# A change to a kernel

A Trainium2 kernel in raw Bass. Each change is traced through the code before it is run; then its result is given, and at the end why.

## The inputs

From the reference program:

~~~python
kernel_name = 'mk_prb_d1_jaxref_r8_406f87'
_drawn_inputs = setup_inputs
def setup_inputs(seed: int=0):
    np.random.seed(seed)
    _w = jnp.asarray
    def _L0_attn_setup():
        import jax, jax.numpy as jnp
        import numpy as np
        D_MODEL = 128
        H = 16
        BZ = 64
        key = jax.random.key(seed)
        ks = jax.random.split(key, 9)
        B, N = (4, 512)
        s = 1.0 / np.sqrt(D_MODEL)
        x = jax.random.normal(ks[0], (B, N, D_MODEL), jnp.float32)
        Wq = jax.random.normal(ks[1], (D_MODEL, D_MODEL), jnp.float32) * s
        Wk = jax.random.normal(ks[2], (D_MODEL, D_MODEL), jnp.float32) * s
        Wv = jax.random.normal(ks[3], (D_MODEL, D_MODEL), jnp.float32) * s
        Wo = jax.random.normal(ks[4], (D_MODEL, D_MODEL), jnp.float32) * s
        bq = jax.random.normal(ks[5], (D_MODEL,), jnp.float32) * 0.01
        bk = jax.random.normal(ks[6], (D_MODEL,), jnp.float32) * 0.01
        bv = jax.random.normal(ks[7], (D_MODEL,), jnp.float32) * 0.01
        bo = jax.random.normal(ks[8], (D_MODEL,), jnp.float32) * 0.01
        return {'x': x, 'Wq': Wq, 'bq': bq, 'Wk': Wk, 'bk': bk, 'Wv': Wv, 'bv': bv, 'Wo': Wo, 'bo': bo}
    _L0_attn_in = _L0_attn_setup()
    def _L0_ffn_setup():
        import jax, jax.numpy as jnp
        import numpy as np
        BS, L, D = (4, 256, 128)
        H, E, K = (8, 16, 2)
        HD = D // H
        I = 512 // H
        key = jax.random.key(seed)
        ks = jax.random.split(key, 10)
        s = lambda k, shp, fan: jax.random.normal(k, shp, jnp.float32) / np.sqrt(fan)
        return {'x': jax.random.normal(ks[0], (BS, L, D), jnp.float32), 'Wm': s(ks[1], (D, D), D), 'bm': jnp.zeros((D,), jnp.float32), 'expert_emb': jax.random.normal(ks[2], (HD, E), jnp.float32), 'W1': s(ks[3], (E, HD, I), HD), 'b1': jnp.zeros((E, I), jnp.float32), 'W2': s(ks[4], (E, I, HD), I), 'b2': jnp.zeros((E, HD), jnp.float32), 'Wo': s(ks[5], (D, D), D), 'bo': jnp.zeros((D,), jnp.float32)}
    _L0_ffn_in = _L0_ffn_setup()
    _d = {'L0_attn_x': _L0_attn_in['x'], 'L0_attn_Wq': _L0_attn_in['Wq'], 'L0_attn_bq': _L0_attn_in['bq'], 'L0_attn_Wk': _L0_attn_in['Wk'], 'L0_attn_bk': _L0_attn_in['bk'], 'L0_attn_Wv': _L0_attn_in['Wv'], 'L0_attn_bv': _L0_attn_in['bv'], 'L0_attn_Wo': _L0_attn_in['Wo'], 'L0_attn_bo': _L0_attn_in['bo'], 'L0_ffn_Wm': _L0_ffn_in['Wm'], 'L0_ffn_bm': _L0_ffn_in['bm'], 'L0_ffn_expert_emb': _L0_ffn_in['expert_emb'], 'L0_ffn_W1': _L0_ffn_in['W1'], 'L0_ffn_b1': _L0_ffn_in['b1'], 'L0_ffn_W2': _L0_ffn_in['W2'], 'L0_ffn_b2': _L0_ffn_in['b2'], 'L0_ffn_Wo': _L0_ffn_in['Wo'], 'L0_ffn_bo': _L0_ffn_in['bo']}
    _x0 = _d['L0_attn_x']
    _d['L0_attn_x'] = jax.random.normal(jax.random.fold_in(jax.random.key(seed), 1), (16, 512, 128), dtype=_x0.dtype)
    del _x0
    return _d
def setup_inputs(seed=0):
    import zlib
    import numpy as np
    out = dict(_drawn_inputs(seed))
    spreads = {'L0_ffn_bm': (0.0, 0.1),
     'L0_ffn_b1': (0.0, 0.1),
     'L0_ffn_b2': (0.0, 0.1),
     'L0_ffn_bo': (0.0, 0.1)}
    factors = {'L0_attn_bq': 38.231, 'L0_attn_bk': 64.0, 'L0_attn_bv': 5.843, 'L0_attn_bo': 6.164}
    for name, (base, spread) in spreads.items():
        noise = np.random.default_rng([zlib.crc32(name.encode()), seed]).standard_normal(out[name].shape)
        drawn = base * np.exp(spread * noise) if base else spread * noise
        out[name] = jnp.asarray(drawn.astype(out[name].dtype))
    for name, factor in factors.items():
        out[name] = (out[name] * factor).astype(out[name].dtype)
    return out
~~~

## The kernel

This version passes the check below. Parts that the changes do not touch are left out, as marked.

~~~python
from contextlib import ExitStack
import concourse.bass as bass
from concourse import mybir
F32 = mybir.dt.float32
BF16 = mybir.dt.bfloat16
U32 = mybir.dt.uint32
ALU = mybir.AluOpType
ACT = mybir.ActivationFunctionType
AX = mybir.AxisListType
B, N, D = 16, 512, 128
P = 128
NT = N // P
AH, AD = 16, 8
NG = AH // 2
BZ = 64
NBK = N // BZ
FH, FD = 8, 16
NE, HID = 16, 64
NTILE = NE * HID // P
# ... lines 20 to 26 stand in the diff
FFN_ROWS = len(TERMS) * FD
GATE_ROWS = 3 * NE
BIG = 3.0e38
HEAD_ORDER = [0, 2, 4, 6, 1, 3, 5, 7]
GROUPS = FH * NTILE // 2
# ... lines 32 to 34 left out
PAIR_WIDTH = sum(UNIT_WIDTH)
# ... lines 36 to 40 left out
def key_range(i):
    if i == 0:
        return 0, N
# ... lines 44 to 58 stand in the diff
    def up(self, k=1):
        self.n += k
        return self.base + self.n
    @property
    def now(self):
        return self.base + self.n
# ... lines 65 to 79 stand in the diff
def program(nc, x, wq, bq, wk, bk, wv, bv, wo_a, wm, bm, emb, w1b1, w2, b2, wo_f, bo_a, bo_f,
            ident_d, gate_spread_d, head_sum_d, den_spread_d, rank_d, minus_d, out):
    with ExitStack() as ctx:
# ... lines 83 to 86 left out
        def sem(name):
            return ctx.enter_context(nc.semaphore(name))
        wq_sb, wk_sb, wv_sb, wm_sb, wof_sb = (sb(n, [P, D]) for n in ("wq", "wk", "wv", "wm", "wof"))
# ... lines 90 to 125 left out
        q_parts, k_parts, t_parts, g_parts = (sb(n, [P, 3, N], BF16) for n in
                                              ("q_parts", "k_parts", "t_parts", "g_parts"))
# ... lines 128 to 133 left out
        q_st = sb("q_st", [P, NG, N], BF16)
        k_st = sb("k_st", [P, 2, NG, N], BF16)
        k_dg = sb("k_dg", [P, NG, 2 * N], BF16)
        v_dg = sb("v_dg", [P, NBK, NG, 32])
# ... lines 138 to 148 left out
        u_bank, g_bank, s_bank, c_bank = (ps(n, [P, N]) for n in ("u_bank", "g_bank", "s_bank", "c_bank"))
        const_in = sem("const_in")
        made = sem("made")
        w1_split = sem("w1_split")
        w1_in = sem("w1_in")
        x_in, xr_in = sem("x_in"), sem("xr_in")
# ... lines 155 to 161 stand in the diff
        ring_full, ring_free = sem("ring_full"), sem("ring_free")
        u_full, u_free = sem("u_full"), sem("u_free")
        g_full, g_free = sem("g_full"), sem("g_free")
        s_full, s_free = sem("s_full"), sem("s_free")
        c_full, c_free = sem("c_full"), sem("c_free")
        hid_ready, gated_ready, prob_ready = sem("hid_ready"), sem("gated_ready"), sem("prob_ready")
        comb_ready, o_ready, on_ready = sem("comb_ready"), sem("o_ready"), sem("on_ready")
        k_turn, kd_in, halves_added = sem("k_turn"), sem("kd_in"), sem("halves_added")
        xb_ready, y_out = sem("xb_ready"), sem("y_out")
        dve_done, act_done, pool_done = sem("dve_done"), sem("act_done"), sem("pool_done")
        x_rows = x.rearrange("(b t p) d -> b p t d", p=P, t=NT)
        out_rows = out.rearrange("(b t p) d -> b p t d", p=P, t=NT)
        loads = [
            (wm_sb[:, :], wm), (ident[:, :], ident_d), (wq_sb[:, :], wq), (wk_sb[:, :], wk),
# ... lines 176 to 186 left out
        def _(sp):
            x_used, xr_used, c_seen, ring_seen = Count(), Count(), Count(), Count()
            q_s, k_s, t_s, g_s, m_s = Count(), Count(), Count(), Count(), Count()
            counts = [x_used, xr_used, c_seen, ring_seen, q_s, k_s, t_s, g_s, m_s]
            def load_x(b):
# ... lines 192 to 221 stand in the diff
                        r = HALF * ab + AD * s
                        sp.dma_start(k_dg[r:r + AD, :, N * ab:N * (ab + 1)],
                                     k_turned[HALF * ab:HALF * (ab + 1), part, :]).then_inc(kd_in, 16)
            def place_max():
                for h in range(2):
                    sp.wait_ge(m_split, m_s.up())
                    for ab in range(2):
                        for part in range(3):
                            r = HALF * ab + QK_ROWS + part
# ... lines 231 to 238 stand in the diff
                for dst, src in loads:
                    sp.dma_start(dst, src).then_inc(const_in, 16)
                sp.wait_ge(made, N_MADE)
                for ab in range(2):
                    r = HALF * ab + QK_ROWS
                    sp.dma_start(k_dg[r:r + 3, :, N * ab:N * (ab + 1)], minus_d).then_inc(w1_in, 16)
                sp.wait_ge(w1_split, 1)
                for s, (_, part) in enumerate(TERMS):
                    sp.dma_start(w1_st[FD * s:FD * (s + 1), :], w1parts[0:FD, part, :]).then_inc(w1_in, 16)
# ... lines 248 to 279 stand in the diff
            def power():
                pool.wait_ge(var_ready, var_s.up())
                nc.gpsimd.tensor_tensor(rstd[:, :], var_eps[:, :], minus_half[:, :], ALU.pow).then_inc(rstd_ready, 1)
            zeros = zero_col[:, :].broadcast_to([P, N])
            def split(src, parts, done):
                link(nc.gpsimd.tensor_tensor(parts[:, 0, :], src, zeros, ALU.add))
                link(nc.gpsimd.tensor_tensor(qk_tmp[:, :], src, parts[:, 0, :], ALU.subtract))
# ... lines 287 to 313 stand in the diff
                nc.gpsimd.memset(q_st[:, :, :].bitcast(U32), 0).then_inc(made, 1)
                nc.gpsimd.memset(k_st[:, :, :, :].bitcast(U32), 0).then_inc(made, 1)
                nc.gpsimd.memset(k_dg[:, :, :].bitcast(U32), 0).then_inc(made, 1)
                pool.wait_ge(const_in, 16 * len(loads))
                pool.wait_ge(made, N_MADE)
# ... lines 319 to 341 stand in the diff
            ring_s, l2_s, g_s, s_s, c_s, o1_s = (Count() for _ in range(6))
            counts = [ring_s, l2_s, g_s, s_s, c_s, o1_s]
            def take_xnT():
                act.wait_ge(s_full, s_s.up())
                nc.scalar.activation(xnT[:, :], s_bank[:, :], ACT.Identity).then_inc(s_free, 1)
# ... lines 347 to 355 stand in the diff
                act.wait_ge(c_full, c_s.up())
                nc.scalar.activation(k32[:, :], c_bank[:, :], ACT.Identity, bias=bias3[:, 1:2]).then_inc(c_free, 1)
            def copy_gates(n):
                act.wait_ge(g_full, g_s.up())
# ... lines 360 to 366 stand in the diff
                        if gi >= G_RING and gi % 2 == 0:
# ... lines 368 to 389 stand in the diff
                        at = n * UNIT_WIDTH[0]
# ... lines 391 to 410 stand in the diff
            step = Count()
            x_s, r_s, sf, cf, uf, gf, pz_s = (Count() for _ in range(7))
            m_s, t_s, g_s, t_in_s, g_in_s, m_in_s, xb_s, y_s, comb_s, v_s, o_s = (Count() for _ in range(11))
            counts = [step, x_s, r_s, sf, cf, uf, gf, pz_s, m_s, t_s, g_s, t_in_s, g_in_s, m_in_s, xb_s, y_s,
                      comb_s, v_s, o_s]
            def link(ins):
                ins.then_inc(dve_done, 1)
                dve.wait_ge(dve_done, step.up())
# ... lines 419 to 423 left out
            def norm_stats():
                dve.wait_ge(x_in, x_s.up(16))
                for j in range(NT):
                    ins = nc.vector.bn_stats(stats[:, j, :], xt[:, j, :])
                link(ins)
                nc.vector.tensor_copy(idle[:, :], bias3[:, 0:1])
                for j in range(NT):
                    ins = nc.vector.bn_aggr(mean_var[:, j, :], stats[:, j, :])
                link(ins)
                nc.vector.tensor_scalar(var_eps[:, :], mean_var[:, :, 1], EPS, None, ALU.add).then_inc(var_ready, 1)
            def normalise():
                dve.wait_ge(rstd_ready, r_s.up())
                for j in range(NT):
                    ins = nc.vector.tensor_scalar(xn[:, j, :], xt[:, j, :], mean_var[:, j, 0:1], rstd[:, j:j + 1],
                                                  ALU.subtract, ALU.mult)
                ins.then_inc(xn_ready, 1)
# ... lines 440 to 445 stand in the diff
                split(t32[:, :], t_parts, dve_tmp[:, :], t_split)
                dve.wait_ge(t_split, t_s.up())
            R = NT * FH // 4
            def by_expert(t):
                return t[:, :].rearrange("p (r e h) -> p r h e", r=R, h=4)
# ... lines 451 to 461 stand in the diff
                        link(nc.vector.scalar_tensor_tensor(c1[:, :], z[:, :], 0.0, rank[:, :], ALU.is_equal, ALU.mult))
                    else:
                        link(nc.vector.scalar_tensor_tensor(z2[:, :], one1[:, :], -BIG, z[:, :], ALU.mult, ALU.add))
                        link(nc.vector.tensor_reduce(per_head(1, False), by_expert(z2), AX.X, ALU.max))
                        link(nc.vector.tensor_tensor(by_expert(one2), by_expert(z2), per_head(1), ALU.is_equal))
                        link(nc.vector.tensor_tensor(c1[:, :], one2[:, :], rank[:, :], ALU.mult))
                    link(nc.vector.tensor_reduce(per_head(2 + n, False), by_expert(c1), AX.X, ALU.max))
                    link(nc.vector.tensor_tensor(by_expert(one), by_expert(c1), per_head(2 + n), ALU.is_equal))
                link(nc.vector.tensor_tensor(c1[:, :], one1[:, :], one2[:, :], ALU.add))
                dve.wait_ge(pz_ready, pz_s.up())
                link(nc.vector.tensor_reduce(per_head(4, False), by_expert(pz), AX.X, ALU.add))
                link(nc.vector.reciprocal(top[:, 5, :], top[:, 4, :]))
                link(nc.vector.tensor_tensor(z2[:, :], pz[:, :], c1[:, :], ALU.mult))
                nc.vector.tensor_tensor(by_expert(c1), by_expert(z2), per_head(5), ALU.mult).then_inc(gate_ready, 1)
            def take_gates():
                dve.wait_ge(s_full, sf.up())
                nc.vector.tensor_copy(gT32[:, :], s_bank[:, :]).then_inc(s_free, 1)
                dve.wait_ge(s_free, sf.now)
                wait(dve, g_in, g_in_s.now)
                g_in_s.up(16 * 6)
                split(gT32[:, :], g_parts, dve_tmp[:, :], g_split)
                dve.wait_ge(g_split, g_s.up())
            def take_v():
                dve.wait_ge(s_full, sf.up())
                for m in range(NBK):
                    for ab in range(2):
                        rows = slice(HALF * ab, HALF * (ab + 1))
                        src = s_bank[rows, m * HALF:(m + 1) * HALF].rearrange("p (g d) -> p g d", d=AD)
                        bias = bv_sb[rows, HALF * ab:HALF * (ab + 1)].rearrange("p (g d) -> p g d", d=AD)
                        ins = nc.vector.tensor_tensor(v_dg[rows, m, :, 16 * ab:16 * ab + AD], src, bias, ALU.add)
                ins.then_inc(s_free, 1)
            def take_max(g, c):
                bank, full, free, cnt = ((s_bank, s_full, s_free, sf), (c_bank, c_full, c_free, cf))[c % 2]
# ... lines 495 to 501 left out
            def take_mT(h):
                rows = slice(0, MXR)
                dve.wait_ge(s_full, sf.up())
                nc.vector.tensor_copy(mT32[:, :], s_bank[rows, 0:P]).then_inc(s_free, 1)
                dve.wait_ge(s_free, sf.now)
                wait(dve, m_in, m_in_s.now)
                m_in_s.up(16 * 6)
                split(mT32[:, :], m_parts[:, h, :, :], m_tmp[:, :], m_split)
                dve.wait_ge(m_split, m_s.up())
# ... lines 511 to 514 left out
            def take_comb():
                dve.wait_ge(c_full, cf.up())
                nc.vector.tensor_copy(combT[:, :], c_bank[:, :]).then_inc(c_free, 1)
            def take_o(grp):
                bank, full, free = ((u_bank, u_full, u_free), (g_bank, g_full, g_free))[grp]
                dve.wait_ge(full, uf.up() if grp == 0 else gf.now)
                nc.vector.tensor_copy(o_sb[:, grp, :], bank[:, :]).then_inc(free, 1)
            def normalise_o(grp):
                bank, full, free, cnt = ((c_bank, c_full, c_free, cf), (s_bank, s_full, s_free, sf))[grp]
                dve.wait_ge(full, cnt.up())
                nc.vector.reciprocal(rden[:, grp, :], bank[:, :]).then_inc(free, 1)
                dve.wait_ge(free, cnt.now)
                nc.vector.tensor_tensor(o_sb[:, grp, :], o_sb[:, grp, :], rden[:, grp, :], ALU.mult).then_inc(on_ready, 1)
            def finish():
                dve.wait_ge(xb_ready, xb_s.up())
                wait(dve, y_out, y_s.now)
                y_s.up(16)
# ... lines 532 to 538 stand in the diff
                        normalise_o(0)
                    if gi == 4:
                        if with_out:
                            take_o(1)
                        take_v()
                        if with_out:
# ... lines 545 to 550 stand in the diff
                    if gi >= LAG and (gi - LAG) % 2 == 0:
                        gate_half(half)
                        half += 1
                    for chunk in rest:
# ... lines 555 to 560 stand in the diff
                nc.vector.memset(v_dg[:, :, :, :], 0.0).then_inc(made, 1)
                nc.vector.memset(mx[0][:, :], 0.0)
                nc.vector.memset(mx[1][:, :], 0.0)
                dve.wait_ge(made, N_MADE)
                for ab in range(2):
                    rows = slice(HALF * ab, HALF * (ab + 1))
                    ins = nc.vector.memset(v_dg[rows, :, :, 16 * ab + AD:16 * ab + AD + 1], 1.0)
                link(ins)
                dve.wait_ge(const_in, 16 * len(loads))
                norm_stats()
                split(w1raw, w1parts, w1tmp, w1_split)
# ... lines 572 to 598 stand in the diff
                    normalise_o(0)
                    normalise_o(1)
                    finish()
            over_batches(dve, counts, prologue, body)
# ... lines 603 to 612 stand in the diff
            def turn_xn():
                pe.wait_ge(xn_ready, xn_s.up())
                claim(s_free, s_uses)
# ... lines 616 to 629 stand in the diff
                ins.then_inc(s_full, 1)
            def turn_gates():
                pe.wait_ge(gate_ready, gate_s.up())
                claim(s_free, s_uses)
# ... lines 634 to 636 left out
            def values():
                claim(s_free, s_uses)
                for m in range(NBK):
                    for ab in range(2):
                        ins = mm(s_bank[HALF * ab:HALF * (ab + 1), m * HALF:(m + 1) * HALF],
                                 xnT[:, m * BZ:(m + 1) * BZ], wv_sb[:, HALF * ab:HALF * (ab + 1)], start=True, stop=True)
                ins.then_inc(s_full, 1)
            def score_chunk(g, c):
                bank, full, free, uses = ((s_bank, s_full, s_free, s_uses), (c_bank, c_full, c_free, c_uses))[c % 2]
                claim(free, uses)
                for i, col in CHUNKS[c]:
                    lo, hi = key_range(i)
                    for ab in range(2):
                        ins = mm(bank[HALF * ab:HALF * (ab + 1), col:col + hi - lo],
                                 q_st[:, g, i * BZ:(i + 1) * BZ], k_st[:, ab, g, lo:hi], start=True, stop=True)
                ins.then_inc(full, 1)
            def turn_max(h):
                pe.wait_ge(c_free, c_uses.now)
                claim(s_free, s_uses)
                nc.tensor.transpose(s_bank[:, 0:P], mx[h][:, :], ident[:, :]).then_inc(s_full, 1)
            def hidden(gi):
                h = HEAD_ORDER[gi // 4]
                for a in range(2):
                    t = 2 * (gi % 4) + a
                    ins = mm(ring[:, gi % 2, a, :], w1_st[:, t * P:(t + 1) * P], t_st[:, h, :], start=True, stop=True)
                ins.then_inc(ring_full, 1)
            def second(n):
                h, u = HEAD_ORDER[n // 2], n % 2
                claim(g_free, g_uses)
                mm(g_bank[:, :], gate_spread[0:HALF + GATE_ROWS, 2 * (h % 2) + u, :], g_st[0:HALF + GATE_ROWS, h // 2, :],
                   start=True, stop=True).then_inc(g_full, 1)
                claim(u_free, u_uses)
                pe.wait_ge(hid_ready, hid_s.now + 2 * (n + 1))
# ... lines 670 to 674 left out
            def combine():
                pe.wait_ge(halves_added, added_s.up(FH))
                claim(c_free, c_uses)
                mm(c_bank[:, :], b2_sb[:, :], gT32[:, :], start=True, stop=False, skip_group_check=True)
                for group in range(2):
                    for q in range(4):
                        ins = mm(c_bank[32 * q:32 * (q + 1), :], head_sum[:, group, :], gated[:, 8 * group + 2 * q, :],
                                 start=False, stop=(group == 1), skip_group_check=True)
                ins.then_inc(c_full, 1)
# ... lines 684 to 691 left out
            def attend(grp, ms):
# ... lines 693 to 695 left out
                for m in ms:
                    for lo, width in query_runs(m):
                        n = next(k for k in range(2) if m in [a for a, _ in UNITS[k]])
# ... lines 699 to 706 left out
            def spread_den(grp):
                bank, full, free, uses = ((c_bank, c_full, c_free, c_uses), (s_bank, s_full, s_free, s_uses))[grp]
                claim(free, uses)
                pe.wait_ge((u_free, g_free)[grp], (u_uses, g_uses)[grp].now)
                mm(bank[:, :], den_spread[:, :], o_sb[:, grp, :], start=True, stop=True).then_inc(full, 1)
            def project_out():
                claim(c_free, c_uses)
                pe.wait_ge(on_ready, on_s.up(2))
                for j in range(NT):
                    tok = slice(j * P, (j + 1) * P)
                    mm(c_bank[:, tok], combT[:, tok], wof_sb[:, :], start=True, stop=False)
# ... lines 718 to 724 stand in the diff
                        if gi == 0:
                            pe.wait_ge(t_in, t_in_s.up(16 * len(TERMS)))
                        if gi < 2:
                            if with_out:
                                pe.wait_ge(prob_ready, prob_s.now + gi - 1)
                        else:
                            pe.wait_ge(hid_ready, hid_s.now + gi - 1)
                        hidden(gi)
                    if with_out:
                        if gi < 4:
                            attend(1, [2 * gi, 2 * gi + 1])
                            if gi == 0:
                                spread_den(0)
                        if gi == OUT_AT:
                            project_out()
                    if gi == 4:
                        values()
                        if with_out:
                            spread_den(1)
# ... lines 744 to 750 stand in the diff
                    if gi >= LAG and (gi - LAG) % 2 == 0:
                        second(half)
                        half += 1
                    for chunk in rest:
# ... lines 755 to 760 stand in the diff
                pe.wait_ge(made, N_MADE)
                turn_xn()
# ... lines 763 to 774 stand in the diff
                    for n in range(2):
                        if g == 0:
                            pe.wait_ge(hid_ready, hid_s.now + n - 1)
# ... lines 778 to 796 stand in the diff
                        attend(0, [2 * (g - 4), 2 * (g - 4) + 1])
# ... lines 798 to 804 stand in the diff
                    spread_den(0)
                    spread_den(1)
                    project_out()
            over_batches(pe, counts, prologue, body)
def kernel(**inputs):
# ... lines 810 to 816 left out
    def pair_cols(w):
        return w.reshape(-1, NG, 2, AD).transpose(0, 2, 3, 1).reshape(-1, D)
    wv = a["L0_attn_Wv"].reshape(D, NG, 2, AD).transpose(0, 2, 1, 3).reshape(D, D)
    bv = a["L0_attn_bv"].reshape(NG, 2, AD).transpose(1, 0, 2).reshape(1, D)
    wo_a = _np.zeros((4, 2, 16, 2, D), f32)
    wo_a[:, :, :AD] = a["L0_attn_Wo"].reshape(2, 4, 2, AD, D).transpose(1, 2, 3, 0, 4)
# ... lines 823 to 826 left out
    for hp in range(FH // 2):
        for ab in range(2):
            emb[:, hp, ab, ab, :, hp] = a["L0_ffn_expert_emb"]
            b2[ab, :, hp, hp, ab, :] = a["L0_ffn_b2"]
# ... lines 831 to 835 left out
    gate_spread = _np.zeros((2, HALF, 2, 2, NE // 2, FD), _ml.bfloat16)
    for ab in range(2):
        for part in range(3):
            for e in range(NE):
                gate_spread[ab, NE * part + e, ab, e // 8, e % 8, :] = 1
    head_sum = _np.zeros((NE // 2, FD, 2, 2, FD), f32)
    for o in range(FD):
        for ab in range(2):
            head_sum[:, o, ab, ab, o] = 1
    den_spread = _np.zeros((8, 16, 8, 16), f32)
    for k in range(8):
        den_spread[k, AD, k, :] = 1
    arrays = {
        "x": a["L0_attn_x"].reshape(B * N, D),
# ... lines 850 to 857 left out
        "minus": _np.full((3, NG * N), -1, _ml.bfloat16),
# ... lines 859 to 865 left out
    args.append(nc.dram_tensor("out_0", (B * N, D), _mybir.dt.from_np(_np.dtype("float32")), kind="ExternalOutput").ap())
    program(nc, *args)
    r = _run(nc, [feed], core_ids=[0])
    return r.results[0]["out_0"].reshape(B, N, D)
~~~

## The check

Each version is built for the chip and then run in the instruction-level simulator with its race detector on. The run must end, and the outputs must be finite and agree with the reference within bounds. A version can fail by a data race, a semaphore race, a deadlock, NaN or inf, wrong values, a read of memory that it has not written, or a refusal by the build. The simulator fills memory that was never written with NaN and refuses most reads of bytes that still belong to an earlier tile. The race detector takes semaphore waits and drains, with what follows from them, as order. Queue order serves between TensorE's matmuls and transposes, except in the row-tile case below; on another engine it does not order a compute instruction's write after an earlier compute instruction's read, whatever the distance. It also counts as data races, when nothing orders them, two engines on one PSUM bank and 32-partition quadrant, reads included; two matmuls from different row tiles of one tiling mode into one bank and quadrant; and two Pool instructions in which different Q7 cores both read or both write the same 16 partitions, the cores being counted from each operand's start partition. A wait on an engine's compute instruction covers its earlier compute instructions. Most reads of SBUF or PSUM bytes last written under another tensor's name are refused, padding included.

## Change 1, to the kernel above

~~~diff
--- before.py
+++ after.py
@@ -20,7 +20,7 @@
 EPS = 1e-5
 SCALE = float(AD) ** -0.5
 TERMS = [(0, 0), (0, 1), (0, 2), (1, 0), (1, 1), (2, 0)]
-QK_DMAS = 4 * len(TERMS)
+HEAD_DMAS = 2 * len(TERMS)
 MXR = NG * NBK // 2
 QK_ROWS = len(TERMS) * AD
 HALF = 64
@@ -44,15 +44,19 @@
     return BZ * (i - 1), BZ * min(i + 2, NBK)
 CHUNKS = [[(0, 0)], [(1, 0), (2, 192), (7, 384)], [(3, 0), (4, 192)], [(5, 0), (6, 192)]]
 REDUCES = [[(0, 0, 1, 512)], [(1, 0, 2, 192), (7, 384, 1, 128)], [(3, 0, 2, 192)], [(5, 0, 2, 192)]]
-FIRST_CHUNK = 8
-MAX_AT = (21, GROUPS + 1)
+FIRST_CHUNK = 6
+MAX_AT = (19, GROUPS - 1)
 LAG = 5
 OUT_AT = 8
-PREP_S, PREP_C, OUT_S, OUT_C = 3, 3, 1, 2
-GELU_S, GELU_C, SUM_C = 2 * NG + 3, 2 * NG, 1
+STATS_AT, NORM_AT = 12, 17
+TURN_AT = GROUPS - 2
+T_AT, Q_AT, K_AT = GROUPS, GROUPS + 2, GROUPS + 3
+OUT_S, CHUNK_S, GATES_S = 1, 2 * NG + 2, 1
+OUT_C, CHUNK_C, SUM_C = 2, 2 * NG, 1
 def chunks_at(gi):
     here = [k for k in range(4 * NG) if FIRST_CHUNK + 3 * k // 4 == gi]
     return here[:1], here[1:]
+BEFORE_OUT_C = sum(k % 2 for gi in range(OUT_AT) for part in chunks_at(gi) for k in part)
 class Count:
     def __init__(self):
         self.base, self.n = 0, 0
@@ -65,15 +69,16 @@
 def over_batches(eng, counts, prologue, body):
     prologue()
     before = [c.n for c in counts]
-    body(0, True)
+    body(0, True, True)
     per = [c.n - k for c, k in zip(counts, before)]
-    with eng.Fori(1, B - 1, 1) as b:
+    with eng.Fori(1, B - 2, 1) as b:
         for c, k, p in zip(counts, before, per):
             c.base, c.n = b * p + k, 0
-        body(b, True)
+        body(b, True, True)
     for c, k, p in zip(counts, before, per):
-        c.base, c.n = (B - 1) * p + k, 0
-    body(B - 1, False)
+        c.base, c.n = (B - 2) * p + k, 0
+    body(B - 2, True, False)
+    body(B - 1, False, False)
 def wait(eng, sem, value):
     if not (isinstance(value, int) and value <= 0):
         eng.wait_ge(sem, value)
@@ -155,7 +160,7 @@
         var_ready, rstd_ready, xn_ready = sem("var_ready"), sem("rstd_ready"), sem("xn_ready")
         q_split, k_split = sem("q_split"), sem("k_split")
         t_split, g_split, m_split = sem("t_split"), sem("g_split"), sem("m_split")
-        t_in, g_in, qk_in, m_in = sem("t_in"), sem("g_in"), sem("qk_in"), sem("m_in")
+        t_in, g_in, q_in, k_in, m_in = (sem(n) for n in ("t_in", "g_in", "q_in", "k_in", "m_in"))
         pz_ready = sem("pz_ready")
         gate_ready = sem("gate_ready")
         v_ready = sem("v_ready")
@@ -192,30 +197,32 @@
                 wait(sp, xn_ready, x_used.now)
                 x_used.up()
                 sp.dma_start(xt[:, :, :], x_rows[b]).then_inc(x_in, 16)
-            def restack_ffn():
+            def restack_t():
                 sp.wait_ge(t_split, t_s.up())
                 for s, (part, _) in enumerate(TERMS):
                     sp.dma_start(t_st[FD * s:FD * (s + 1), :, :], t_parts[:, part, :]).then_inc(t_in, 16)
+            def restack_k():
+                sp.wait_ge(k_split, k_s.up())
+                for ab in range(2):
+                    for s, (_, part) in enumerate(TERMS):
+                        r = HALF * ab + AD * s
+                        sp.dma_start(k_st[r:r + AD, ab, :, :],
+                                     k_parts[HALF * ab:HALF * (ab + 1), part, :]).then_inc(k_in, 16)
+            def restack_g():
                 sp.wait_ge(g_split, g_s.up())
                 for ab in range(2):
                     for part in range(3):
                         r = HALF * ab + NE * part
                         sp.dma_start(g_st[r:r + NE, :, :],
                                      g_parts[HALF * ab:HALF * (ab + 1), part, :]).then_inc(g_in, 16)
-            def restack_qk():
+            def restack_q():
                 wait(sp, ring_full, ring_seen.now)
                 sp.wait_ge(q_split, q_s.up())
                 for ab in range(2):
                     for s, (part, _) in enumerate(TERMS):
                         r = HALF * ab + AD * s
                         sp.dma_start(q_st[r:r + AD, :, :],
-                                     q_parts[HALF * ab:HALF * (ab + 1), part, :]).then_inc(qk_in, 16)
-                sp.wait_ge(k_split, k_s.up())
-                for ab in range(2):
-                    for s, (_, part) in enumerate(TERMS):
-                        r = HALF * ab + AD * s
-                        sp.dma_start(k_st[r:r + AD, ab, :, :],
-                                     k_parts[HALF * ab:HALF * (ab + 1), part, :]).then_inc(qk_in, 16)
+                                     q_parts[HALF * ab:HALF * (ab + 1), part, :]).then_inc(q_in, 16)
                 sp.wait_ge(k_turn, k_s.now)
                 for ab in range(2):
                     for s, (_, part) in enumerate(TERMS):
@@ -231,8 +238,8 @@
                             sp.dma_start(q_st[r:r + 1, 4 * h:4 * h + 4, :],
                                          m_parts[:, h, part, HALF * ab:HALF * (ab + 1)]).then_inc(m_in, 16)
                 ring_seen.up(GROUPS + 2 * NG)
-            def store(b):
-                sp.wait_ge(c_free, c_seen.up(OUT_C))
+            def store(b, before):
+                sp.wait_ge(c_free, c_seen.up(OUT_C + before))
                 sp.dma_start(out_rows[b], y[:, :, :]).then_inc(y_out, 16)
             def prologue():
                 load_x(0)
@@ -248,32 +255,36 @@
                 for part in range(3):
                     r = FFN_ROWS + part
                     sp.dma_start(w1_st[r:r + 1, :], w1parts[FD:FD + 1, part, :]).then_inc(w1_in, 16)
-                restack_ffn()
-                restack_qk()
+                load_x(1)
+                restack_t()
+                restack_k()
+                restack_g()
+                restack_q()
                 place_max()
-                c_seen.up(PREP_C + GELU_C)
-            def body(b, more):
-                if more:
-                    load_x(b + 1)
+                c_seen.up(3 + CHUNK_C + 3)
+            def body(b, more, more2):
+                if more2:
+                    load_x(b + 2)
                 wait(sp, xb_ready, xr_used.now)
                 xr_used.up()
                 sp.dma_start(xr[:, :, :], x_rows[b]).then_inc(xr_in, 16)
+                if more:
+                    restack_t()
+                    restack_k()
+                    restack_g()
+                    restack_q()
                 c_seen.up(SUM_C)
-                if more:
-                    restack_ffn()
-                    restack_qk()
-                    c_seen.up(PREP_C)
-                store(b)
+                store(b, BEFORE_OUT_C if more else 0)
                 if more:
                     place_max()
-                    c_seen.up(GELU_C)
+                    c_seen.up(CHUNK_C - BEFORE_OUT_C + (3 if more2 else 0))
             over_batches(sp, counts, prologue, body)
             sp.wait_ge(y_out, 16 * B)
         @block.gpsimd
         def _(pool):
             step = Count()
-            var_s, q_s, k_s, xr_s, q_in_s, c_s, kd_in_s, u_s = (Count() for _ in range(8))
-            counts = [step, var_s, q_s, k_s, xr_s, q_in_s, c_s, kd_in_s, u_s]
+            var_s, q_s, k_s, xr_s, q_in_s, k_in_s, c_s, kd_in_s, u_s = (Count() for _ in range(9))
+            counts = [step, var_s, q_s, k_s, xr_s, q_in_s, k_in_s, c_s, kd_in_s, u_s]
             def link(ins):
                 ins.then_inc(pool_done, 1)
                 pool.wait_ge(pool_done, step.up())
@@ -287,27 +298,32 @@
                 link(nc.gpsimd.tensor_tensor(parts[:, 1, :], qk_tmp[:, :], zeros, ALU.add))
                 nc.gpsimd.tensor_tensor(parts[:, 2, :], qk_tmp[:, :], parts[:, 1, :], ALU.subtract).then_inc(done, 1)
             def split_qk():
-                wait(pool, qk_in, q_in_s.now)
-                q_in_s.up(QK_DMAS * 16)
-                pool.wait_ge(c_free, c_s.up(2))
+                wait(pool, q_in, q_in_s.now)
+                q_in_s.up(HEAD_DMAS * 16)
+                pool.wait_ge(c_free, c_s.up())
                 split(q32[:, :], q_parts, q_split)
                 pool.wait_ge(q_split, q_s.up())
+                wait(pool, k_in, k_in_s.now)
+                k_in_s.up(HEAD_DMAS * 16)
                 pool.wait_ge(c_free, c_s.up())
                 split(k32[:, :], k_parts, k_split)
                 pool.wait_ge(k_split, k_s.up())
                 wait(pool, kd_in, kd_in_s.now)
-                kd_in_s.up(16 * 2 * len(TERMS))
+                kd_in_s.up(HEAD_DMAS * 16)
                 for part in range(3):
                     ins = nc.gpsimd.tensor_tensor(
                         k_turned[:, part, :].rearrange("p (k m) -> p m k", m=NBK),
                         k_parts[:, part, :].rearrange("p (m k) -> p m k", m=NBK),
                         zero_col[:, :].unsqueeze(2).broadcast_to([P, NBK, BZ]), ALU.add)
                 ins.then_inc(k_turn, 1)
-            def add_halves():
+            def gelu_phase(early):
                 for j in range(FH):
                     pool.wait_ge(u_free, u_s.up(2))
                     nc.gpsimd.tensor_tensor(gated[:, 2 * j, :], gated[:, 2 * j, :], gated[:, 2 * j + 1, :],
                                             ALU.add).then_inc(halves_added, 1)
+                    if early and j == 1:
+                        power()
+                c_s.up(CHUNK_C + (1 if early else 0))
             def prologue():
                 nc.gpsimd.memset(zero_col[:, :], 0.0).then_inc(made, 1)
                 nc.gpsimd.memset(minus_half[:, :], -0.5).then_inc(made, 1)
@@ -319,23 +335,20 @@
                 nc.gpsimd.tensor_tensor(bo_sb[:, :], bo_two[:, 0, :], bo_two[:, 1, :], ALU.add).then_inc(made, 1)
                 pool.wait_ge(made, N_MADE + 1)
                 power()
+                c_s.up()
                 split_qk()
-                c_s.up(GELU_C)
-                add_halves()
-            def body(b, more):
-                if more:
-                    power()
+                gelu_phase(True)
+            def body(b, more, more2):
                 pool.wait_ge(xr_in, xr_s.up(16))
                 pool.wait_ge(c_free, c_s.now)
                 for j in range(NT):
                     ins = nc.gpsimd.tensor_tensor(xb[:, j, :], xr[:, j, :], bo_sb[:, :], ALU.add)
                 ins.then_inc(xb_ready, 1)
-                c_s.up(SUM_C)
                 if more:
                     split_qk()
-                    c_s.up(OUT_C + GELU_C)
+                    c_s.up(SUM_C + OUT_C)
                     u_s.up()
-                    add_halves()
+                    gelu_phase(more2)
             over_batches(pool, counts, prologue, body)
         @block.scalar
         def _(act):
@@ -347,9 +360,8 @@
             def gate_exp():
                 act.wait_ge(s_free, s_s.up())
                 nc.scalar.activation(pz[:, :], z[:, :], ACT.Exp).then_inc(pz_ready, 1)
-                s_s.up()
             def take_q():
-                act.wait_ge(c_full, c_s.up(2))
+                act.wait_ge(c_full, c_s.up())
                 nc.scalar.activation(q32[:, :], c_bank[:, :], ACT.Identity, bias=bq_scaled[:, :],
                                      scale=SCALE).then_inc(c_free, 1)
             def take_k():
@@ -360,7 +372,9 @@
                 if n >= 2:
                     act.wait_ge(u_free, l2_s.now + n - 1)
                 nc.scalar.activation(gates[:, n % 2, :], g_bank[:, :], ACT.Identity).then_inc(g_free, 1)
-            def gelu_phase():
+            def gelu_phase(early):
+                s_s.up(CHUNK_S)
+                c_s.up(CHUNK_C)
                 for gi in range(GROUPS + LAG):
                     if gi < GROUPS:
                         act.wait_ge(ring_full, ring_s.up())
@@ -368,22 +382,29 @@
                             act.wait_ge(u_full, l2_s.now + (gi - G_RING) // 2 + 1)
                         nc.scalar.activation(hid[:, gi % G_RING, :, :], ring[:, gi % 2, :, :],
                                              ACT.Gelu).then_inc(hid_ready, 1)
+                    if early and gi == TURN_AT:
+                        take_xnT()
                     if gi >= LAG and (gi - LAG) % 2 == 0:
                         copy_gates((gi - LAG) // 2)
+                    if early and gi == Q_AT:
+                        c_s.up()
+                        take_q()
+                    if early and gi == K_AT:
+                        take_k()
                 l2_s.up(2 * FH)
-                s_s.up(GELU_S)
-                c_s.up(GELU_C)
+                s_s.up()
             def prologue():
                 act.wait_ge(const_in, 16 * len(loads))
                 nc.scalar.mul(bq_scaled[:, :], bias3[:, 0:1], SCALE).then_inc(act_done, 1)
                 act.wait_ge(act_done, 1)
                 take_xnT()
                 gate_exp()
+                s_s.up(GATES_S)
+                c_s.up()
                 take_q()
                 take_k()
-                gelu_phase()
-            def body(b, more):
-                c_s.up(SUM_C)
+                gelu_phase(True)
+            def body(b, more, more2):
                 for g in range(NG):
                     for n in range(2):
                         act.wait_ge(ring_full, ring_s.up())
@@ -391,20 +412,15 @@
                         src = ring[:, n, :, :].rearrange("p a n -> p (a n)")[:, 0:UNIT_WIDTH[n]]
                         nc.scalar.activation(prob_half[g // 4][:, g % 4, at:at + UNIT_WIDTH[n]], src,
                                              ACT.Exp).then_inc(prob_ready, 1)
-                    if more and g == 0:
-                        take_xnT()
-                    if more and g == 4:
-                        take_q()
-                    if more and g == 5:
+                    if more and g == 1:
                         gate_exp()
-                    if more and g == 6:
-                        take_k()
+                c_s.up(SUM_C)
                 if more:
-                    s_s.up(OUT_S)
+                    s_s.up(GATES_S + OUT_S)
                     c_s.up(OUT_C)
                     l2_s.up()
                     g_s.up()
-                    gelu_phase()
+                    gelu_phase(more2)
             over_batches(act, counts, prologue, body)
         @block.vector
         def _(dve):
@@ -440,6 +456,7 @@
             def take_t():
                 dve.wait_ge(c_full, cf.up())
                 nc.vector.tensor_scalar(t32[:, :], c_bank[:, :], bias3[:, 2:3], None, ALU.add).then_inc(c_free, 1)
+            def split_t():
                 dve.wait_ge(c_free, cf.now)
                 wait(dve, t_in, t_in_s.now)
                 t_in_s.up(16 * len(TERMS))
@@ -451,11 +468,12 @@
             def per_head(k, spread=True):
                 v = top[:, k, :].rearrange("p (r h) -> p r h", h=4)
                 return v.unsqueeze(3).broadcast_to([P, R, 4, NE]) if spread else v
-            def route():
+            def take_logits():
                 dve.wait_ge(s_full, sf.up())
                 zp = s_bank[:, :].rearrange("p (r e h) -> p r h e", r=R, h=4)
                 link(nc.vector.tensor_reduce(per_head(0, False), zp, AX.X, ALU.max))
                 nc.vector.tensor_tensor(by_expert(z), zp, per_head(0), ALU.subtract).then_inc(s_free, 1)
+            def route():
                 dve.wait_ge(s_free, sf.now)
                 for n, (zz, one) in enumerate([(z, one1), (z2, one2)]):
                     if n == 0:
@@ -532,7 +550,7 @@
                 dve.wait_ge(c_full, cf.up())
                 nc.vector.tensor_tensor(y[:, :, :].rearrange("p t d -> p (t d)"), c_bank[:, :],
                                         xb[:, :, :].rearrange("p t d -> p (t d)"), ALU.add).then_inc(c_free, 1)
-            def gelu_phase(with_out):
+            def gelu_phase(with_out, early):
                 half = 0
                 for gi in range(GROUPS + LAG):
                     if with_out and gi == 0:
@@ -545,6 +563,12 @@
                             normalise_o(1)
                     if with_out and gi == OUT_AT:
                         finish()
+                    if early and gi == STATS_AT:
+                        norm_stats()
+                    if early and gi == NORM_AT:
+                        normalise()
+                    if early and gi == TURN_AT:
+                        sf.up()
                     first, rest = chunks_at(gi)
                     for chunk in first:
                         take_max(chunk // 4, chunk % 4)
@@ -555,6 +579,10 @@
                         take_max(chunk // 4, chunk % 4)
                     if gi in MAX_AT:
                         take_mT(MAX_AT.index(gi))
+                    if early and gi == T_AT:
+                        take_t()
+                if early:
+                    take_logits()
             def prologue():
                 nc.vector.memset(t_st[:, :, :], 1.0).then_inc(made, 1)
                 nc.vector.memset(g_st[:, :, :].bitcast(U32), 0).then_inc(made, 1)
@@ -572,27 +600,23 @@
                 normalise()
                 sf.up()
                 take_t()
+                split_t()
+                take_logits()
                 route()
-                cf.up()
                 take_gates()
-                cf.up()
-                gelu_phase(False)
-            def body(b, more):
+                cf.up(2)
+                gelu_phase(False, True)
+            def body(b, more, more2):
                 if more:
-                    norm_stats()
-                    normalise()
+                    split_t()
+                    route()
+                    cf.up(2)
                 take_comb()
-                if more:
-                    sf.up()
-                    take_t()
-                    route()
-                    cf.up()
                 take_o(0)
                 if more:
                     take_gates()
-                    cf.up()
                     gf.up()
-                    gelu_phase(True)
+                    gelu_phase(True, more2)
                 else:
                     gf.up()
                     take_o(1)
@@ -603,10 +627,11 @@
         @block.tensor
         def _(pe):
             mm = nc.tensor.matmul
+            xnT_at, t_at = [None], [None]
             xn_s, s_uses, c_uses, u_uses, g_uses, ring_uses = (Count() for _ in range(6))
-            gate_s, hid_s, prob_s, added_s, t_in_s, g_in_s, qk_s, m_s, kd_s, on_s = (Count() for _ in range(10))
+            gate_s, hid_s, prob_s, added_s, t_in_s, g_in_s, q_s, k_s, m_s, kd_s, on_s = (Count() for _ in range(11))
             counts = [xn_s, s_uses, c_uses, u_uses, g_uses, ring_uses, gate_s, hid_s, prob_s, added_s, t_in_s, g_in_s,
-                      qk_s, m_s, kd_s, on_s]
+                      q_s, k_s, m_s, kd_s, on_s]
             def claim(free, uses):
                 wait(pe, free, uses.now)
                 uses.up()
@@ -616,14 +641,16 @@
                 for j in range(NT):
                     ins = nc.tensor.transpose(s_bank[:, j * P:(j + 1) * P], xn[:, j, :], ident[:, :])
                 ins.then_inc(s_full, 1)
+                xnT_at[0] = s_uses.now
+            def project_t():
+                pe.wait_ge(s_free, xnT_at[0])
+                project(wm_sb, c_bank, c_free, c_uses, c_full)
+                t_at[0] = c_uses.now
             def project(weight, bank, free, uses, full):
                 claim(free, uses)
                 mm(bank[:, :], weight[:, :], xnT[:, :], start=True, stop=True).then_inc(full, 1)
-            def project_t():
-                wait(pe, s_free, s_uses.now)
-                project(wm_sb, c_bank, c_free, c_uses, c_full)
             def logits():
-                pe.wait_ge(c_free, c_uses.now)
+                pe.wait_ge(c_free, t_at[0])
                 claim(s_free, s_uses)
                 for j in range(NT):
                     ins = mm(s_bank[:, j * P:(j + 1) * P], t32[:, j * P:(j + 1) * P], emb_sb[:, :], start=True, stop=True)
@@ -718,7 +745,7 @@
                     for grp in range(2):
                         ins = mm(c_bank[:, tok], o_sb[:, grp, tok], woa_sb[:, grp, :], start=False, stop=(grp == 1))
                 ins.then_inc(c_full, 1)
-            def gelu_phase(with_out):
+            def gelu_phase(with_out, early):
                 half = 0
                 for gi in range(GROUPS + LAG):
                     if gi < GROUPS:
@@ -744,7 +771,10 @@
                     if gi == LAG:
                         pe.wait_ge(g_in, g_in_s.up(16 * 6))
                     if gi == FIRST_CHUNK:
-                        pe.wait_ge(qk_in, qk_s.up(16 * QK_DMAS))
+                        pe.wait_ge(k_in, k_s.up(16 * HEAD_DMAS))
+                        pe.wait_ge(q_in, q_s.up(16 * HEAD_DMAS))
+                    if early and gi == TURN_AT:
+                        turn_xn()
                     first, rest = chunks_at(gi)
                     for chunk in first:
                         score_chunk(chunk // 4, chunk % 4)
@@ -755,6 +785,14 @@
                         score_chunk(chunk // 4, chunk % 4)
                     if gi in MAX_AT:
                         turn_max(MAX_AT.index(gi))
+                    if early and gi == T_AT:
+                        project_t()
+                    if early and gi == Q_AT:
+                        project(wq_sb, c_bank, c_free, c_uses, c_full)
+                    if early and gi == K_AT:
+                        project(wk_sb, c_bank, c_free, c_uses, c_full)
+                if early:
+                    logits()
                 hid_s.up(GROUPS)
             def prologue():
                 pe.wait_ge(const_in, 16 * len(loads))
@@ -763,12 +801,12 @@
                 project_t()
                 logits()
                 project(wq_sb, c_bank, c_free, c_uses, c_full)
+                project(wk_sb, c_bank, c_free, c_uses, c_full)
                 turn_gates()
-                project(wk_sb, c_bank, c_free, c_uses, c_full)
                 pe.wait_ge(w1_in, 16 * 11)
-                gelu_phase(False)
-            def body(b, more):
-                pe.wait_ge(kd_in, kd_s.up(16 * 2 * len(TERMS)))
+                gelu_phase(False, True)
+            def body(b, more, more2):
+                pe.wait_ge(kd_in, kd_s.up(16 * HEAD_DMAS))
                 for g in range(NG):
                     if g % 4 == 0:
                         pe.wait_ge(m_in, m_s.up(16 * 6))
@@ -778,19 +816,8 @@
                         else:
                             pe.wait_ge(prob_ready, prob_s.now + 2 * g + n - 1)
                         shifted(g, n)
-                    if g == 0:
+                    if g == 1:
                         combine()
-                    if more:
-                        if g == 0:
-                            turn_xn()
-                        if g == 1:
-                            project_t()
-                        if g == 2:
-                            logits()
-                        if g == 3:
-                            project(wq_sb, c_bank, c_free, c_uses, c_full)
-                        if g == 5:
-                            project(wk_sb, c_bank, c_free, c_uses, c_full)
                     if g >= 4:
                         if g == 4:
                             pe.wait_ge(prob_ready, prob_s.now + 8)
@@ -798,7 +825,7 @@
                 prob_s.up(2 * NG)
                 if more:
                     turn_gates()
-                    gelu_phase(True)
+                    gelu_phase(True, more2)
                 else:
                     pe.wait_ge(prob_ready, prob_s.now)
                     attend(1, range(NBK))
~~~

### Trace

1. Hunks in order.
- Constants: `HEAD_DMAS` = 12; `FIRST_CHUNK` 6; `MAX_AT` (19, 31); new schedule points and bank counts; `BEFORE_OUT_C`.
- `over_batches`: two flags, loop over 1..13, bodies 14 and 15 unrolled.
- Semaphores: `qk_in` becomes `q_in` and `k_in`.
- SP: `restack_t/k/g/q`, `load_x` two batches ahead, `store(b, before)`.
- Pool: separate q/k waits; `power()` inside `gelu_phase`.
- ACT: `take_xnT`, `take_q`, `take_k` inside `gelu_phase`; `gate_exp` at g == 1.
- DVE: stats, normalise, `take_t`, `take_logits` move early; `split_t` and `route` open the body.
- PE: `xnT_at`, `t_at`, early projections and logits, `combine` at g == 1.

2. Schedule numbers. NTILE = 8, GROUPS = 32, and gi runs 0..36. Chunk k sits at 6+3k//4: k=0,1 at gi 6, k=2 at 7, k=3 at 8, k=15 at 17, k=16,17 at 18, k=31 at 29. The first 16 chunks precede gi 19 and the rest precede gi 31. TURN_AT = 30, T_AT = 32, Q_AT = 34, K_AT = 35, all below 37. `BEFORE_OUT_C` counts odd k in gi 6 and 7, which is k=1 only, so it is 1.

3. Do the `c_bank` counts agree on five engines?
- PE prologue: t 1, q 2, k 3, sixteen odd chunks to 19, T 20, Q 21, K 22. Body 0: combine 23, `spread_den(0)` 24, chunk 1 is 25, `project_out` 26, fifteen chunks to 41, T 42, Q 43, K 44. Period 22.
- DVE: take_t 1, `cf.up(2)` 3, chunks 19, take_t 20; body `cf.up(2)` 22, comb 23, normalise_o(0) 24, chunk 25, finish 26, chunks 41, take_t 42.
- ACT: 1, q 2, k 3, `c_s.up(CHUNK_C)` 19, up 20, q 21, k 22; body 23, 25, 41, 42, 43, 44.
- Pool: 1, 2, 3, then +17 = 20; body splits 21, 22, +3 = 25, +17 = 42.
- SP: 3+16+3 = 22, SUM 23, store up(3) = 26, then 15+3 gives 44.
All match, including the chunk that now precedes the output projection.

4. Does `s_bank` agree, with `turn_xn` falling before the second `turn_max`? PE prologue: xn 1, logits 2, gates 3, values 4, even chunks 20, max 21, xn 22 (gi 30), max 23 (gi 31), logits 24. Body: gates 25, values 26, spread_den(1) 27, chunks 43, max 44, xn 45, max 46, logits 47. ACT: 1, 2, 3, +18 = 21, xnT 22, +1 = 23; body gate_exp waits `s_free` 24, +2 = 26, +18 = 44, xnT 45, 46. DVE: up at TURN_AT gives 22, take_mT 23, take_logits 24; the body's `route` waits `s_free` at `sf.now` = 24. These agree; the period is 23.

5. Do the last bodies drift? Body 14 is rebased to 14p+k with `more2` False. Relative to body 0 it ends at c 41 and s 44 on PE plus max 45. ACT has 23+1+2+18+1 = 45; DVE agrees. Pool adds only 16, giving 41; SP adds 15, giving 41. Body 15: combine 42, spread 43, output 44; SP waits 41+1+2 = 44 with `before` = 0. Loads: prologue 0 and 1; bodies 0..13 load 2..15. No index reaches 16.

6. Can `xt` be overwritten early? `load_x(1)` waits `xn_ready` ≥ 1 and `load_x(2)` waits ≥ 2, set by the early `normalise()` at gi 17. `norm_stats` waits `x_in` 32 before that, so loads never share a semaphore in flight. Closed by `wait(sp, xn_ready, x_used.now)`.

7. Can Pool's `power()` hold DVE for ever? Pool at j == 1 needs four half results; DVE's half 3 is at gi 5+2·3 = 11. `norm_stats` follows at 12 and raises `var_ready`; DVE needs `rstd_ready` only at 17. Pool needs no later DVE work. `var_eps` is rewritten after DVE has waited for the former `rstd_ready`; `rstd` is rewritten after `var_ready`, which follows the old normalise. No cycle.

8. `xnT`, `t32`, `q32`, `k32` overwrites. At gi 30 ACT writes `xnT` after `s_full` 22 or 45; PE's `values()` was at gi 4, and a wait on the transpose covers it because matmuls complete in program order, as the Trainium skill's TensorE page states. `project_t` waits `pe.wait_ge(s_free, xnT_at[0])`, whose value comes from the same phase. `logits` waits `t_at[0]` (20, 42), take_t's release. Old `q32` was read by Pool before `q_split`, then restack_q, `q_in`, PE gi 6, and `c_full` 21/43 order ACT's new write. `k32` has the same chain through `k_in`. DVE's `t32` read ended before `t_split`, which it waits itself. Closed.

9. `restack_k` no longer stands behind `wait(sp, ring_full, ...)`. Could it overwrite `k_st` under a reader? The last printed reader is `score_chunk` at gi 29. SP comes from `place_max`, whose second `m_split` follows `turn_max(1)` at gi 31, so those reads are complete. `shifted` is left out; `kd_in` guards it and the constant -1 rows lie in `k_dg`, so it points to `k_dg`, but its lines are not printed. `k_dg` writes remain in `restack_q` behind `ring_full` 48 (32+16), and `q_st` too.

10. `t_st`: its last `hidden(31)` precedes `turn_max(1)` on PE, and `restack_t` follows that `m_split`. `g_st`: the last `second(15)` at gi 35 precedes `turn_gates`, whose `s_full` orders `g_split`. `place_max(0)` writes groups 0..3 after gi 19, when chunks read only g ≥ 4. Closed.

11. Are split semaphores ambiguous? Each restack adds 12·16 = 192. Pool waits the former 192 on `q_in` before a new q split and on `k_in` before a new k split; PE waits both at gi 6. A next set of DMAs begins only after those splits, so full counts are unambiguous.

12. Deadlock around the tail. PE gi 30 needs DVE through gi 28. ACT does gelu 30 before waiting for the transpose, and `hidden(31)` needs ACT only through gelu 29, so it can proceed. `turn_max(1)` needs ACT's release. PE's `second(13)` precedes it. At gi 35 PE issues `second(15)` before the k projection; ACT runs `copy_gates(15)` before `take_k`. Orders agree.

13. Body start. DVE's `route` waits `pz_ready`; ACT gives it after the g == 1 exponentials, and PE reaches them needing only ACT and already released banks. `combine` claims `c_free` 22, given by ACT's early `take_k`. DVE takes comb after route, then o(0), then gates; PE later issues `turn_gates` after `gate_ready`. SP order t, k, g, q, store: `g_split` needs nothing from `restack_q`; PE needs `q_in` only at gi 6. The store's 26 is met at gi 8, before `place_max`'s split at 19. No cycle.

14. `xb`: Pool's write in body 1 waits `c_free` 42, above finish's 26. `z`: rewritten by `take_logits` after DVE waited `pz_ready`. `top` slot 0 is linked before use. New SBUF tensors: none; moved operands stay on engines that already used them.

15. Forecast. No counted wait disagrees and no cycle appears. The riskiest new access is the `k_st` restack without the ring wait; the preceding `sp.wait_ge(m_split, m_s.up())` closes it against `score_chunk`. The remainder of doubt is in `shifted` and in other unprinted lines. The version is expected to pass.

Verdict before the run: it passes the check (chance of passing: 86 in 100).

### Result

The version passed the check.

## Why change 1 passed

A near version read memory that it had not written, or went out of bounds:

~~~text
RuntimeError: Attempt to read data for sbuf tensor y (id: 71) accessed memory that's uninitialized
~~~

From that version to this one:

~~~diff
--- before.py
+++ after.py
@@ -57,4 +57,5 @@
     here = [k for k in range(4 * NG) if FIRST_CHUNK + 3 * k // 4 == gi]
     return here[:1], here[1:]
+BEFORE_OUT_C = sum(k % 2 for gi in range(OUT_AT) for part in chunks_at(gi) for k in part)
 class Count:
     def __init__(self):
@@ -238,6 +239,6 @@
                                          m_parts[:, h, part, HALF * ab:HALF * (ab + 1)]).then_inc(m_in, 16)
                 ring_seen.up(GROUPS + 2 * NG)
-            def store(b):
-                sp.wait_ge(c_free, c_seen.up(OUT_C))
+            def store(b, before):
+                sp.wait_ge(c_free, c_seen.up(OUT_C + before))
                 sp.dma_start(out_rows[b], y[:, :, :]).then_inc(y_out, 16)
             def prologue():
@@ -274,8 +275,8 @@
                     restack_q()
                 c_seen.up(SUM_C)
-                store(b)
+                store(b, BEFORE_OUT_C if more else 0)
                 if more:
                     place_max()
-                    c_seen.up(CHUNK_C + (3 if more2 else 0))
+                    c_seen.up(CHUNK_C - BEFORE_OUT_C + (3 if more2 else 0))
             over_batches(sp, counts, prologue, body)
             sp.wait_ge(y_out, 16 * B)
~~~

The easiest place to break is `store(b, before)`, because `c_free` counts every release of `c_bank`, whichever work made it. `FIRST_CHUNK = 6` puts chunk 1, the only odd chunk before `OUT_AT = 8`, ahead of the output projection.

In body 0 the count starts at 22. `combine` makes it 23, `spread_den(0)` 24, chunk 1 25, and the release in `finish`, which writes `y`, 26. `sp.wait_ge(c_free, c_seen.up(OUT_C + before))` waits for 23 + 2 + 1 = 26, so the DMA reads a written `y`.

The near version waited for 25, which chunk 1's release meets before `finish`. Its message names `y` as uninitialized, which fits the store in body 0. The rule is the code's: a threshold on a shared release counter must count every release up to the producer's. Subtracting `BEFORE_OUT_C` afterwards keeps the later targets right: 26 + 15 + 3 = 44.

Before the change, `FIRST_CHUNK = 8` protected `up(OUT_C)`, since `project_out()` is issued ahead of the chunks of gi 8.

The moved early work holds too. `xnT_at` and `t_at` name the right releases, and `m_split` orders `restack_k` after the last `score_chunk`.

On a chip. No chip run of this version is shown, and a pass in the simulator leaves that open.

The trace in hindsight. The forecast was right. Step 3 decided it: it places chunk 1 at 25 and finds "store up(3) = 26", matching `finish`. Step 15 ranked the `k_st` restack as riskiest; the near run shows the store threshold broke.

Step 13 is false: "needing only ACT and already released banks". The body also waits for `kd_in` and `m_in`, and `combine` waits for `halves_added`. The first comes from SP's earlier `restack_q`, the second from its earlier `place_max` and the third from Pool's previous phase, so no cycle follows.

Steps 3, 4 and 7 assume one release per `take_max` or half, whose lines are left out, and step 9 leaned on the unprinted `shifted`. The pass settles these doubts for the simulator only.

To carry over. When work is moved ahead of a producer whose release is counted on a shared semaphore, recount the absolute threshold of every waiter, including the store's, and the offsets added after it.
